# A change to a kernel

A Trainium2 kernel in Tile. Each change is traced through the code before it is run; then its result is given, and at the end why.

## The inputs

From the reference program:

~~~python
kernel_name = 'mk_gnn_preln_d1_gnn_r8_851e41'
_drawn_inputs = setup_inputs
def setup_inputs(seed: int=0):
    np.random.seed(seed)
    _w = jnp.asarray
    def _rec_inputs():
        import jax
        import jax.numpy as jnp
        _gk = jax.random.key(seed)
        x = -0.000202 + 1 * jax.random.normal(jax.random.fold_in(_gk, 1), (12500, 128), jnp.float32)
        src = jax.random.randint(jax.random.fold_in(_gk, 2), (200000,), 0, 12500, jnp.int32)
        dst = jnp.minimum((12500 * jax.random.uniform(jax.random.fold_in(_gk, 3), (200000,)) ** 2.0).astype(jnp.int32), 99999)
        _o = jnp.argsort(dst, stable=True)
        src = src[_o]
        dst = dst[_o]
        edge_attr_64 = 0.000155561 + 1.00019 * jax.random.normal(jax.random.fold_in(_gk, 11), (200000, 64), jnp.float32)
        return (x, src, dst, edge_attr_64)
    x, src, dst, edge_attr_64 = _rec_inputs()
    def _L0_gnn_setup():
        import jax, jax.numpy as jnp
        import numpy as np
        N_NODES, N_EDGES = (6250, 75000)
        NODE_DIM, EDGE_DIM = (128, 64)
        H, HD = (4, 32)
        key = jax.random.key(seed)
        k = jax.random.split(key, 6)
        node_features = jax.random.normal(k[0], (N_NODES, NODE_DIM), jnp.float32)
        edge_indices = jax.random.randint(k[1], (2, N_EDGES), 0, N_NODES, jnp.int32)
        edge_features = jax.random.normal(k[2], (N_EDGES, EDGE_DIM), jnp.float32)
        W_node = jax.random.normal(k[3], (H * HD, NODE_DIM), jnp.float32) / np.sqrt(NODE_DIM).astype(np.float32)
        W_edge = jax.random.normal(k[4], (H * HD, EDGE_DIM), jnp.float32) / np.sqrt(EDGE_DIM).astype(np.float32)
        a = jax.random.normal(k[5], (H, 3 * HD), jnp.float32)
        return {'node_features': node_features, 'edge_indices': edge_indices, 'edge_features': edge_features, 'W_node': W_node, 'W_edge': W_edge, 'a': a}
    _L0_gnn_all = _L0_gnn_setup()
    _L0_gnn_in = {k: v for k, v in _L0_gnn_all.items() if k in ('W_node', 'W_edge', 'a')}
    del _L0_gnn_all
    return {'x': x, 'src': src, 'dst': dst, 'edge_attr_64': edge_attr_64, 'L0_gnn_W_node': _L0_gnn_in['W_node'], 'L0_gnn_W_edge': _L0_gnn_in['W_edge'], 'L0_gnn_a': _L0_gnn_in['a']}
def setup_inputs(seed=0):
    import zlib
    import numpy as np
    out = dict(_drawn_inputs(seed))
    spreads = {}
    factors = {}
    for name, (base, spread) in spreads.items():
        noise = np.random.default_rng([zlib.crc32(name.encode()), seed]).standard_normal(out[name].shape)
        drawn = base * np.exp(spread * noise) if base else spread * noise
        out[name] = jnp.asarray(drawn.astype(out[name].dtype))
    for name, factor in factors.items():
        out[name] = (out[name] * factor).astype(out[name].dtype)
    return out
~~~

## The kernel

This version passes the check below. Parts that the changes do not touch are left out, as marked.

~~~python
from contextlib import ExitStack
import concourse.bass as bass
import concourse.tile as tile
from concourse import mybir
from concourse.masks import make_identity
from concourse._compat import with_exitstack
F32 = mybir.dt.float32
BF16 = mybir.dt.bfloat16
I32 = mybir.dt.int32
AF = mybir.ActivationFunctionType
OP = mybir.AluOpType
AX = mybir.AxisListType
P = 128
H, HD = 4, 32
HW = HD + 1
D = H * HD
EPS = 1e-5
SLOPE = 0.2
LN2 = 0.6931471805599453
R_CNT, R_SRC, ROW = H * HW, H * HW + 1, H * HW + 5
J = 4
GE = J * P
NE = GE - 1
WIN = 96
SPAN = 92
QG = 4
SBG = 16
PIECES = 3
SIDE = PIECES * H
NODE_T = 9
AT_ONCE = 4
RAW, MORE = 4, 2
QUADS = 8
SETS = max(NODE_T, QG * J)
PAD = 1 << 20
def blocks(total, step):
    return [(i, min(step, total - i)) for i in range(0, total, step)]
# ... lines 38 to 56 left out
):
    nc = tc.nc
    NP = x.shape[0]
    G = dst_rows.shape[0]
    NT = NP // P
    assert NT * P == NP >= N + WIN and x.shape[1] == D == P
    consts = ctx.enter_context(tc.tile_pool(name="consts", bufs=1))
    dram = ctx.enter_context(tc.tile_pool(name="dram", bufs=1, space=bass.MemoryType.DRAM))
    table = dram.tile([NP, ROW], F32, name="table")
    side = dram.tile([NP, SIDE], BF16, name="side")
    ident = consts.tile([P, P], F32, name="ident")
    make_identity(nc, ident)
    eps = consts.tile([P, 1], F32, name="eps")
    nc.vector.memset(eps, EPS)
    part = consts.tile([P, 1], F32, name="part")
    nc.gpsimd.iota(part, pattern=[[0, 1]], base=0, channel_multiplier=1,
                   allow_small_or_imprecise_dtypes=True)
    lane = consts.tile([P, WIN], F32, name="lane")
    nc.gpsimd.iota(lane, pattern=[[1, WIN]], base=0, channel_multiplier=0,
                   allow_small_or_imprecise_dtypes=True)
    ones = consts.tile([P, P], F32, name="ones")
    nc.vector.memset(ones, 1.0)
    srci = consts.tile([P, G, J], I32, name="srci")
    slot = consts.tile([P, G, J], F32, name="slot")
    node_at = consts.tile([P, G], F32, name="node_at")
    is_last = consts.tile([P, G, J], BF16, name="is_last")
    base_row = consts.tile([1, G], I32, name="base_row")
    base_side = consts.tile([1, G], I32, name="base_side")
    cont = consts.tile([1, G], F32, name="cont")
    thru = consts.tile([1, G], F32, name="thru")
    flag = consts.tile([1, 1], I32, name="flag")
    quads = blocks(G, QG)
    nq = len(quads)
# ... lines 90 to 93 left out
    ga_all = consts.tile([P, QUADS, QG, J, ROW], F32, name="ga")
    GA, GATHERED = {}, set()
    def gather(q, rows, width, lo, hi):
        g0, m = quads[q]
        ga = GA[q] = ga_all[:, q % QUADS]
        for i in range(lo, hi):
            n = -(-min(E - (g0 + i) * NE + 1, GE) // P)
            if n < J:
                nc.vector.memset(ga[:, i, n:, :], 0.0)
            for j in range(n):
                nc.gpsimd.indirect_dma_start(
                    out=ga[:, i, j, 0:width], out_offset=None, in_=rows,
                    in_offset=bass.IndirectOffsetOnAxis(ap=srci[:, g0 + i, j:j + 1], axis=0))
    def held_gather(q, i, rows, width):
        nc.vector.memset(ga_all[0:1, q % QUADS, i, 0, 0:1], 0.0)
        gather(q, rows, width, i, i + 1)
    def together(*steps):
        steps = list(steps)
        while steps:
            steps = [st for st in steps if next(st, steps) is not steps]
    by_tile = lambda d, t0, T: d.rearrange("(p t) c -> p t c", p=P)[:, t0:t0 + T, :]
    with tc.manual_schedule():
# ... lines 116 to 122 left out
        def gather_early():
            q, i = early.pop(0)
            held_gather(q, i, x, D)
        wcat = consts.tile([P, ROW], F32, name="wcat")
        heads_of = lambda t: t[:, 0:H * HW].rearrange("p (h w) -> p h w", w=HW)
        wblk = consts.tile([P, 2 * H], F32, name="wblk")
        with tc.tile_pool(name="prep", bufs=1) as prep, tc.tile_pool(
            name="prep_ps", bufs=1, space=bass.MemoryType.PSUM
        ) as prep_ps:
            wn = prep.tile([P, D], F32, name="wn")
            nc.scalar.dma_start(wn, w_node)
            we = prep.tile([P, P], F32, name="we")
            nc.scalar.dma_start(we, w_edge2)
            ab = prep.tile([P, 3, H], F32, name="ab")
# ... lines 137 to 140 left out
            ws_ps = prep_ps.tile([P, 2, H], F32, name="ws_ps")
            nc.tensor.matmul(ws_ps, wn, ab[:, 0:2, :], start=True, stop=True)
            we_ps = prep_ps.tile([P, H], F32, name="we_ps")
# ... lines 144 to 150 left out
        def statistics(pool, rows, T):
            assert nc.vector.BN_STATS_DIM == 6
            stats = pool.tile([P, SETS, 6], F32, name="stats")
# ... lines 154 to 158 left out
            both = pool.tile([P, SETS, 2], F32, name="both")
            nc.vector.tensor_tensor(both[:, :T, :], two[:, :, 0, 1:3], two[:, :, 1, 1:3], op=OP.add)
            apart = pool.tile([P, SETS], F32, name="apart")
# ... lines 162 to 165 left out
            rstd = pool.tile([P, SETS], F32, name="rstd")
            nc.scalar.activation(rstd[:, :T], apart[:, :T], AF.Sqrt, bias=eps, scale=1 / D)
            nc.vector.reciprocal(rstd[:, :T], rstd[:, :T])
            shift = pool.tile([P, SETS], F32, name="shift")
# ... lines 170 to 172 left out
        def scaled(to, rows, T, rstd, shift):
            for t in range(T):
                nc.scalar.activation(to[:, t, :], rows[:, t, :], AF.Relu,
                                     bias=shift[:, t:t + 1], scale=rstd[:, t:t + 1])
                if t % 3 == 2 or t == T - 1:
                    yield
        RAWS = {}
        def gathered_inputs(q):
            return GA[q][:, :raws(q)].rearrange("p g j r -> p (g j) r")[:, :, 0:D]
        def raw_statistics(pool, q):
            RAWS[q] = yield from statistics(pool, gathered_inputs(q), raws(q) * J)
        def raw_scaled(q):
            rows = gathered_inputs(q)
            yield from scaled(rows, rows, raws(q) * J, *RAWS.pop(q))
        def several(n, *steps):
            k = 0
            for st in steps:
                for _ in st:
                    k += 1
                    if k % n == 0:
                        yield
        def converted(q, psum, turn_pool, copy):
# ... lines 195 to 197 left out
            def turned_over(i):
                hT_ps = psum.tile([P, 512], F32, name="acc")
                hT_ps = hT_ps.rearrange("p (j e) -> p j e", j=J)
                for j in range(J):
                    nc.tensor.transpose(hT_ps[:, j, :], ga[:, i, j, 0:D], ident)
                hT = turn_pool.tile([P, J, P], F32, name="hT_e", bufs=2)
                copy(hT, hT_ps)
                made.append(hT)
            turned_over(0)
            for i in range(m):
# ... lines 208 to 210 left out
                for k in range(J // 2):
                    row_ps = psum.tile([P, 512], F32, name="acc")
# ... lines 213 to 223 left out
        stay = ctx.enter_context(tc.tile_pool(name="stay", bufs=1))
        raw_pool = ctx.enter_context(tc.tile_pool(name="raw", bufs=2))
        load = ctx.enter_context(tc.tile_pool(name="load", bufs=3))
        EA, DB, PW = {}, {}, {}
        first = stay.tile([1, G], F32, name="first")
        last = stay.tile([1, G], F32, name="last")
        def fetch_edges(q):
            g0, m = quads[q]
            ea = EA[q] = load.tile([P, QG, 2, P], F32, name="ea")
            nc.sync.dma_start(ea[:, :m], edge_t[:, g0:g0 + m])
            db = DB[q] = load.tile([WIN, QG, GE], I32, name="db", bufs=2)
            nc.sync.dma_start(db[:, :m, :], dst.rearrange("(g e) -> g e", e=GE)[g0:g0 + m]
                              .unsqueeze(0).to_broadcast([WIN, m, GE]))
        with tc.tile_pool(name="node", bufs=2) as node, tc.tile_pool(
            name="node_ps", bufs=2, space=bass.MemoryType.PSUM
        ) as node_ps, tc.tile_pool(name="index", bufs=1) as index, tc.tile_pool(
            name="index_ps", bufs=1, space=bass.MemoryType.PSUM
        ) as index_ps:
            di = index.tile([P, G, J], I32, name="di")
            ends_i = index.tile([1, 2, G], I32, name="ends_i")
# ... lines 244 to 246 left out
            def indexed():
                own = index.tile([1, G], F32, name="own")
# ... lines 249 to 252 left out
                yield
                nc.vector.tensor_scalar(base_row, first, float(4 * D), None, op0=OP.mult)
                nc.vector.tensor_scalar(base_side, first, float(2 * SIDE), None, op0=OP.mult)
                nc.vector.memset(cont[:, 0:1], 0.0)
                nc.vector.tensor_tensor(cont[:, 1:G], own[:, 1:G], last[:, 0:G - 1],
# ... lines 258 to 262 left out
                for k, of in enumerate((first, last)):
                    w = index_ps.tile([P, G], F32, name=f"wide{k}")
                    nc.tensor.matmul(w, ones[0:1, :], of, start=True, stop=True)
                    wide_ps.append(w)
                yield
                nc.vector.tensor_scalar(node_at, wide_ps[0], part, None, op0=OP.add)
                yield
                nc.vector.tensor_tensor(slot, di, wide_ps[0].unsqueeze(2).to_broadcast([P, G, J]),
# ... lines 271 to 275 left out
                yield
                nc.vector.tensor_scalar(slot[0:1, :, 0], cont, -1.0, None, op0=OP.add)
                nc.vector.tensor_copy(is_last[0:1, :, 0], thru)
                yield
# ... lines 280 to 283 left out
            XT, HN, MV = {}, {}, {}
            tgt = node.tile([P, NT, H], F32, name="tgt", bufs=1)
            def load_nodes(b):
                if b < len(sets):
                    t0, T = sets[b]
                    XT[b] = node.tile([P, NODE_T, D], F32, name="xt", bufs=5)
                    nc.sync.dma_start(XT[b][:, :T, :], by_tile(x, t0, T))
            def node_statistics(b):
                if b < len(sets):
                    MV[b] = yield from statistics(node, XT[b], sets[b][1])
            def node_scaled(b):
                if b < len(sets):
                    HN[b] = node.tile([P, NODE_T, D], F32, name="hn", bufs=2)
                    yield from scaled(HN[b], XT.pop(b), sets[b][1], *MV.pop(b))
            waiting = []
            def turn_nodes(b, t1, m, row):
                hT_ps = node_ps.tile([P, 512], F32, name="hT_ps")
                hT_ps = hT_ps[:, 0:3 * P].rearrange("p (t e) -> p t e", e=P)
                for t in range(m):
                    nc.tensor.transpose(hT_ps[:, t, :], HN[b][:, t1 + t, :], ident)
                hT = node.tile([P, 3, P], F32, name="hT")
                nc.vector.tensor_copy(hT[:, :m, :], hT_ps[:, :m, :])
                waiting.append((b, t1, m, hT, row))
            def node_values():
                b, t1, m, hT, row = waiting.pop(0)
                row_ps = node_ps.tile([P, 512], F32, name="row_ps")
                row_ps = row_ps[:, 0:3 * 160].rearrange("p (t r) -> p t r", r=160)
                for t in range(m):
                    nc.tensor.matmul(row_ps[:, t, :ROW], hT[:, t, :], wcat, start=True, stop=True)
                nc.scalar.copy(row[:, t1:t1 + m, :], row_ps[:, :m, :ROW])
                t0, T = sets[b]
                if t1 + m < T:
                    return
                one = row[:, :T, 0:H * HW].rearrange("p t (h w) -> p t h w", w=HW)[:, :, :, HD]
                nc.vector.tensor_copy(tgt[:, t0:t0 + T, :], one)
                nc.vector.memset(one, 1.0)
                nc.vector.memset(row[:, :T, R_CNT:R_CNT + 1], 1.0)
                nc.sync.dma_start(by_tile(table, t0, T), row[:, :T, :])
            def pieces():
                tp = node.tile([P, NT, PIECES, H], BF16, name="tp", bufs=1)
                for k in range(PIECES):
                    nc.vector.tensor_copy(tp[:, :, k, :], tgt)
                    if k < PIECES - 1:
                        nc.vector.tensor_tensor(tgt, tgt, tp[:, :, k, :], op=OP.subtract)
                nc.sync.dma_start(side.rearrange("(p t) c -> p (t c)", p=P),
                                  tp.rearrange("p t k h -> p (t k h)"))
# ... lines 330 to 336 left out
            for b, (t0, T) in enumerate(sets):
                load_nodes(b + 4)
                if b >= len(sets) - 3 and b - len(sets) + 3 < min(2, nq):
                    fetch_edges(b - len(sets) + 3)
                row = node.tile([P, NODE_T, ROW], F32, name="row")
                later = node_statistics(b + 2)
                soon = node_scaled(b + 1)
                for t1, m in blocks(T, 3):
                    turn_nodes(b, t1, m, row)
                    if len(waiting) > 1:
                        node_values()
                    next(later, None)
                    next(soon, None)
                    while n_early - len(early) < min(step * n_early // steps + 1, n_early):
                        gather_early()
                    step += 1
                    if 4 <= b < 8:
                        next(index_steps, None)
                    if b >= len(sets) - 5:
                        next(norm_raw, None)
                together(later, soon)
            assert not early
            node_values()
            pieces()
            together(index_steps)
            together(norm_raw)
    per = SBG // QG
    ends = [2, 2], [3, 3, 2, 2, 2, 2]
    amid = max(nq - sum(ends[0]) - sum(ends[1]), 0)
    supers = []
    for m in ends[0] + [n for _, n in blocks(amid, per)] + ends[1]:
        q0 = sum(supers[-1]) if supers else 0
        supers += [(q0, min(m, nq - q0))] if q0 < nq else []
    of_quad = {q: s for s, (q0, m) in enumerate(supers) for q in range(q0, q0 + m)}
    assert sorted(of_quad) == list(range(nq))
    with tc.tile_pool(name="work", bufs=2) as work, \
            tc.tile_pool(name="turned", bufs=1) as turned, \
            tc.tile_pool(name="ps", bufs=1, space=bass.MemoryType.PSUM) as ps:
        XW, LG, AT, U, DR = {}, {}, {}, {}, {}
        const_ps = ps.tile([P, WIN + G + QG * H], F32, name="const_ps")
        lane_ps, node_ps = const_ps[:, 0:WIN], const_ps[:, WIN:WIN + G]
        share_ps = const_ps[0:WIN, WIN + G:].rearrange("p (g h) -> p g h", h=H)
        nc.vector.tensor_copy(lane_ps, lane)
        nc.vector.tensor_copy(node_ps, node_at)
        tops = consts.tile([1, H, len(supers) + 1], F32, name="tops")
        nc.vector.memset(tops, 0.0)
        def groups(s):
            q0, m = supers[s]
            g0 = quads[q0][0]
            return g0, quads[q0 + m - 1][0] + quads[q0 + m - 1][1] - g0
        U8 = mybir.dt.uint8
        def windows(of, size, g, n):
            return nc.values_load_multi_w_load_instructions(
                of[0:1, g:g + n], engines=[mybir.EngineType.SP], min_val=0, max_val=(N - 1) * size,
                skip_runtime_bounds_check_because="a destination's row, and that is a node")[1]
        as_bytes = lambda d: d.bitcast(U8)
        rows_at = lambda d, at, size, rows=SPAN: as_bytes(d.rearrange("n c -> (n c)"))[
            bass.ds(at, rows * size)].rearrange("(n c) -> n c", c=size)
        moved = lambda q: WIN if q >= nq - 2 else SPAN
        def fetch_windows(q):
            g0, m = quads[q]
            pw = PW[q] = load.tile([SPAN, QG, SIDE], BF16, name="pw")
            xw = XW[q] = work.tile([WIN, QG, D], F32, name="xw", bufs=8)
            at = windows(base_side, 2 * SIDE, g0, m)
            for i in range(m):
                nc.sync.dma_start(as_bytes(pw[:, i, :]), rows_at(side, at[i], 2 * SIDE))
            at = windows(base_row, 4 * D, g0, m)
            for i in range(m):
                nc.sync.dma_start(as_bytes(xw[0:moved(q), i, :]), rows_at(x, at[i], 4 * D, moved(q)))
        def fetch(q):
            if q not in EA:
                fetch_edges(q)
            fetch_windows(q)
            if q not in GATHERED:
                GATHERED.add(q)
                gather(q, table, ROW, raws(q), quads[q][1])
        def fetch_rows(s):
            g0, m = groups(s)
            dr = DR[s] = turned.tile([SBG * H, NE + 2], I32, name="dr", bufs=2)
            nc.sync.dma_start(dr[0:H * m, :],
                              dst_rows[g0:g0 + m, :].unsqueeze(0).to_broadcast([H, m, NE + 2]))
        def open_logits(q):
            if q == supers[of_quad[q]][0]:
                fetch_rows(of_quad[q])
            if q + 2 < nq:
                fetch(q + 2)
            AT[q] = work.tile([SPAN, QG, GE], BF16, name="at")
            LG[q] = ps.tile([P, QG, J, PIECES, H], F32, name="lg")
        def logits(q, i):
            g0, m = quads[q]
            if i >= m:
                return
            ea, db, at, lg = EA[q], DB[q], AT[q], LG[q]
            sw = PW[q][:, i, :]
            nc.vector.tensor_tensor(
                at[:, i, :], node_ps[0:SPAN, g0 + i:g0 + i + 1].to_broadcast([SPAN, GE]),
                db[0:SPAN, i, :],
                op=OP.is_equal)
            for w in range(2):
                for j in (2 * w, 2 * w + 1):
                    nc.tensor.matmul(lg[:, i, j].rearrange("p k h -> p (k h)"),
                                     at[:, i, j * P:(j + 1) * P], sw,
                                     start=i + j == 0, stop=False, skip_group_check=True)
                nc.tensor.matmul(lg[:, i, 2 * w:2 * w + 2, 0, :], ea[:, i, w, :], wblk,
                                 start=False, stop=True, skip_group_check=True)
        def add_sources(q):
            s = of_quad[q]
            g0, m = quads[q]
            s0, sm = groups(s)
            if s not in U:
                U[s] = turned.tile([P, J, SBG * H], F32, name="U", bufs=2)
            u = U[s][:, :, 0:sm * H].rearrange("p j (h g) -> p g j h", h=H)[:, g0 - s0:g0 - s0 + m]
            st = work.tile([P, QG, J, H], F32, name="st")
            nc.vector.tensor_reduce(st[:, :m], LG[q][:, :m].rearrange("p g j k h -> p g j h k"),
                                    AX.X, OP.add)
            nc.vector.tensor_tensor(u, st[:, :m], GA[q][:, :m, :, R_SRC:R_SRC + H], op=OP.add)
            for kept in (EA, DB, PW, AT, LG):
                del kept[q]
        class acc_pool:
            @staticmethod
            def tile(shape, dtype, name):
                return ps.tile(shape, dtype, name=name, bufs=3)
        XS = {}
        def run_on(n):
            unread = ps.tile([P, QG, J, PIECES, H], F32, name="lg")
            unread = unread.rearrange("p i j k h -> p (i j k h)")[:, 0:P]
            for _ in range(n):
                nc.tensor.matmul(unread, ident, ones, start=True, stop=True)
        def softmax(s):
            g0, m = groups(s)
            R = m * H
            dr = DR.pop(s)
            kp = turned.tile([SBG * H, GE + 1], F32, name="kp")
            nc.vector.tensor_tensor(kp[:R, 1:GE], dr[:R, 1:NE + 1], dr[:R, 0:NE], op=OP.is_equal)
            nc.vector.memset(kp[:R, GE:GE + 1], 0.0)
            same, same_next = kp[:R, 1:GE], kp[:R, 2:GE + 1]
            flush()
            u = U.pop(s)
            t_ps = ps.tile([SBG * H, GE], F32, name="t_ps")
            for j in range(J):
                nc.tensor.transpose(t_ps[:R, j * P:(j + 1) * P], u[:, j, :R], ident)
            low = turned.tile([P, NE], F32, name="low")
# ... lines 479 to 481 left out
            nc.vector.tensor_tensor(att, att, low[:R], op=OP.max)
            run = turned.tile([SBG * H, GE], F32, name="run")
            nc.vector.memset(run[:R, 0:1], 0.0)
            run_e = run[:R, 1:GE]
            nc.vector.tensor_tensor_scan(run_e, same, att, initial=0.0, op0=OP.mult, op1=OP.max)
            nc.scalar.copy(low[:R], att)
            ex_ps = ps.tile([P, 2 * J * SBG * H], F32, name="ex_ps", bufs=2)
            other = ex_ps[:, J * SBG * H:]
            row_ps = other[0:1, 0:R]
            nc.tensor.matmul(row_ps, run[:R, GE - 1:GE], ident[:R, :R], start=True, stop=True)
            yield
            ends = turned.tile([1, H, SBG + 1], F32, name="ends")
            nc.vector.tensor_copy(ends[:, :, 0], tops[:, :, s])
            for h in range(H):
                nc.vector.tensor_tensor_scan(ends[:, h, 1:m + 1], thru[:, g0:g0 + m],
                                             row_ps[:, h * m:(h + 1) * m], initial=tops[:, h, s:s + 1],
                                             op0=OP.mult, op1=OP.max)
            nc.vector.tensor_copy(tops[:, :, s + 1], ends[:, :, m])
            into = turned.tile([1, SBG * H], F32, name="into")
            nc.vector.tensor_tensor(into[:, :R].rearrange("o (h g) -> o h g", h=H), ends[:, :, 0:m],
                                    cont[:, g0:g0 + m].unsqueeze(1).to_broadcast([1, H, m]), op=OP.mult)
            col_ps = other[0:R, 0:1]
            nc.tensor.matmul(col_ps, into[:, :R], ones[0:1, 0:1], start=True, stop=True)
            if s == len(supers) - 1:
                run_on(8)
            yield
            col = turned.tile([SBG * H, 1], F32, name="col")
            nc.vector.tensor_copy(col[:R], col_ps)
            nc.vector.tensor_tensor_scan(att, same, att, initial=col[:R], op0=OP.mult, op1=OP.max)
            top = att
            nc.vector.tensor_tensor_scan(top[:, ::-1], same_next[:, ::-1], att[:, ::-1],
                                         initial=0.0, op0=OP.mult, op1=OP.max)
            ex = turned.tile([SBG * H, GE], F32, name="ex")
# ... lines 515 to 517 left out
            fac = turned.tile([SBG * H, 1], F32, name="fac")
# ... lines 519 to 521 left out
            diag = turned.tile([SBG * H, SBG * H], F32, name="diag")
            nc.vector.tensor_scalar(diag[:R, :R], ident[:R, :R], fac[:R], None, op0=OP.mult)
            yield
            for j in range(J):
                nc.tensor.transpose(ex_ps[:, j * SBG * H:j * SBG * H + R], ex[:R, j * P:(j + 1) * P],
                                    ident[:R, :R])
            other = acc_pool.tile([P, 512], F32, name="acc")
            fac_ps = other[:, 0:R]
            nc.tensor.matmul(fac_ps, ones[:R, :], diag[:R, :R], start=True, stop=True)
            facs = turned.tile([P, SBG * H], F32, name="facs", bufs=2)
            nc.scalar.copy(facs[:, :R], fac_ps)
            top_ps = other[:, 512 - J * SBG * H:].rearrange("p (j r) -> p j r", j=J)[:, :, 0:R]
            for j in range(J):
                nc.tensor.transpose(top_ps[:, j, :], run[:R, j * P:(j + 1) * P], ident[:R, :R])
            if s == len(supers) - 1:
                run_on(1)
            xs = turned.tile([P, J, SBG * (H + 1)], F32, name="xs", bufs=2)
            nc.vector.memset(xs[:, :, 0:m], 1.0)
            nc.scalar.copy(xs[:, :, m:m + R], top_ps)
            XS[s] = ex_ps[:, 0:J * SBG * H].rearrange("p (j r) -> p j r", j=J), xs, facs
            yield
        begun = []
        state = {}
        def complete():
            division = state.pop("division", None)
            if begun:
                complete_group(*begun.pop())
            if division:
                divide(*division)
        def complete_group(q, i, ga, hot, pt, acc, fc):
            g0, m = quads[q]
            g = g0 + i
            if g:
                before = state["before"]
                nc.vector.tensor_tensor(
                    ga[0:1, i, 0, 0:H * HW].rearrange("p (h w) -> p h w", w=HW),
                    before[WIN:WIN + 1, 0:H * HW].rearrange("p (h w) -> p h w", w=HW),
                    fc.unsqueeze(2).to_broadcast([1, H, HW]), op=OP.mult)
                nc.scalar.copy(ga[0:1, i, 0, R_CNT:R_CNT + 1], before[WIN:WIN + 1, R_CNT:R_CNT + 1])
            nc.tensor.matmul(acc, hot[:, i, 0, :], ga[:, i, 0, :], start=False, stop=True)
            nc.scalar.copy(pt[:, i, :], acc)
            state["before"] = acc
            parts = {nq - 1: (2, 3), nq - 2: (2,), nq - 3: (3,)}.get(q, ())
            if i + 1 in parts or i == m - 1:
                lo = max([k for k in parts if k <= i], default=0)
                den = work.tile([WIN, QG, H], F32, name="den")[0:moved(q)]
                nc.scalar.activation(den[:, lo:i + 1, :], pt[0:moved(q), lo:i + 1, R_SRC:R_SRC + H],
                                     AF.Exp, scale=-1.0)
                state["division"] = q, pt, den, lo, i + 1
        FREE = 2
        HOT, RES = {}, {}
        def marks(q):
            g0, m = quads[q]
            hot = work.tile([P, QG, J, WIN + 1], F32, name="hot", bufs=3)
            nc.scalar.copy(hot[:, :m, :, WIN], is_last[:, g0:g0 + m, :])
            if q >= nq - FREE:
                for i in range(m):
                    for j in range(J):
                        nc.gpsimd.tensor_scalar(hot[:, i, j, 0:WIN], lane, slot[:, g0 + i, j:j + 1],
                                                None, op0=OP.is_equal)
            return hot
        def sums(q):
            g0, m = quads[q]
            s = of_quad[q]
            s0, sm = groups(s)
            ga = GA.pop(q)
            heads = lambda t: t[:, :, 0:sm * H].rearrange("p j (h g) -> p j h g", h=H)
            ex, xs, facs = XS[s]
            fc = facs[WIN:WIN + 1, 0:sm * H].rearrange("p (h g) -> p h g", h=H)
            pt = work.tile([WIN + 1, QG, ROW], F32, name="pt", bufs=3)
            hot = HOT.pop(q) if q in HOT else marks(q)
            beside = xs[:, :, 0:sm * (H + 1)].rearrange("p j (h g) -> p g j h", g=sm)
            nc.scalar.copy(ga[:, :m, :, R_CNT:R_SRC + H], beside[:, g0 - s0:g0 - s0 + m])
            def weigh(i):
                if i < m:
                    val = ga[:, i, :, 0:H * HW].rearrange("p j (h w) -> p j h w", w=HW)
                    weight = heads(ex)[:, :, :, g0 + i - s0]
                    nc.vector.tensor_tensor(
                        val, val, weight.unsqueeze(3).to_broadcast([P, J, H, HW]), op=OP.mult)
            ahead = 1 if q >= nq - 2 else 0
            for i in range(ahead):
                weigh(i)
            for i in range(m):
                g = g0 + i
                if q == nq - 1 - FREE and i == 1:
                    for k in range(FREE):
                        HOT[nq - FREE + k] = marks(nq - FREE + k)
                weigh(i + ahead)
                if q < nq - FREE:
                    nc.vector.tensor_tensor(
                        hot[:, i, :, 0:WIN], lane_ps.unsqueeze(1).to_broadcast([P, J, WIN]),
                        slot[:, g, :].unsqueeze(2).to_broadcast([P, J, WIN]), op=OP.is_equal)
                acc = ps.tile([P, 512], F32, name="acc", bufs=3)[0:WIN + 1, 0:ROW]
                for j in range(1, J):
                    nc.tensor.matmul(acc, hot[:, i, j, :], ga[:, i, j, :], start=j == 1, stop=False)
                complete()
                begun.append((q, i, ga, hot, pt, acc, fc[:, :, g - s0]))
                yield
        def divide(q, pt, den, lo, hi):
            n, R = hi - lo, moved(q)
            xw = XW[q][0:R, lo:hi]
            pt = pt[0:R, lo:hi]
            den = den[:, lo:hi]
            others = work.tile([WIN, QG], F32, name="others")[0:R]
            nc.vector.tensor_scalar(others[:, :n], pt[:, :, R_CNT], -1.0, float(E),
                                    op0=OP.mult, op1=OP.add)
            nc.vector.tensor_tensor(den, den, others[:, :n].unsqueeze(2).to_broadcast([R, n, H]),
                                    op=OP.mult)
            val = pt[:, :, 0:H * HW].rearrange("p g (h w) -> p g h w", w=HW)
            nc.vector.tensor_tensor(den, den, val[:, :, :, HD], op=OP.add)
            nc.vector.reciprocal(share_ps[0:R, :n, :], den)
            if not lo:
                RES[q] = work.tile([WIN, QG, D], F32, name="res")[0:R]
            res = RES[q][:, lo:hi]
            nc.vector.tensor_tensor(
                res[:, :n, :].rearrange("p g (h d) -> p g h d", d=HD), val[:, :, :, 0:HD],
                share_ps[0:R, :n, :].unsqueeze(3).to_broadcast([R, n, H, HD]), op=OP.mult)
            add = nc.gpsimd if q == nq - 2 or q == nq - 3 and lo else nc.vector
            add.tensor_tensor(res[:, :n, :], res[:, :n, :], xw, op=OP.add)
            at = windows(base_row, 4 * D, quads[q][0] + lo, n)
            for i in range(n):
                nc.sync.dma_start(rows_at(out, at[i], 4 * D, R), as_bytes(res[:, i, :]))
        def all_logits(q):
            flush()
            open_logits(q)
            for i in range(QG):
                logits(q, i)
                yield
            state["logits"] = q
        def flush():
            if "logits" in state:
                add_sources(state.pop("logits"))
        def late(q, copy=nc.scalar.copy):
            return [converted(q, acc_pool, work, copy)]
        def normed(q):
            return several(2, raw_statistics(raw_pool, q), raw_scaled(q))
        def checked():
            bad = turned.tile([1, 2, G], F32, name="bad")
            nc.vector.tensor_tensor(bad[:, 0, :], last, first, op=OP.subtract)
            yield
            nc.vector.tensor_scalar(bad[:, 0, :], bad[:, 0, :], float(SPAN - 1), None, op0=OP.is_gt)
            yield
            nc.vector.tensor_tensor(bad[:, 1, 1:G], first[:, 1:G], first[:, 0:G - 1],
                                    op=OP.subtract)
            yield
            nc.vector.tensor_scalar(bad[:, 1, 1:G], bad[:, 1, 1:G], float(SPAN), None, op0=OP.is_gt)
            nc.vector.tensor_scalar(bad[:, 1, 0:1], first[:, G - 1:G], float(N - SPAN), None,
                                    op0=OP.is_lt)
            yield
            fell = turned.tile([P, -(-G // P)], F32, name="fell")
            nc.vector.memset(fell, 0.0)
            for k, (g0, n) in enumerate(blocks(G, P)):
                rows = turned.tile([P, NE + 1], I32, name="rows")
                nc.scalar.dma_start(rows[:n], dst_rows[g0:g0 + n, 0:NE + 1])
                yield
                falls = turned.tile([P, NE], F32, name="low")
# ... lines 678 to 680 left out
            fell_ps = acc_pool.tile([P, 512], F32, name="acc")[0:1, 0:fell.shape[1]]
            nc.tensor.matmul(fell_ps, ones[:, 0:1], fell, start=True, stop=True)
            worst = turned.tile([1, 3], F32, name="worst")
# ... lines 684 to 686 left out
            yield
            nc.vector.tensor_tensor(worst[:, 2:3], worst[:, 0:1], worst[:, 1:2], op=OP.add)
            nc.vector.tensor_scalar(worst[:, 2:3], worst[:, 2:3], 0.5, None, op0=OP.is_gt)
            nc.vector.tensor_copy(flag, worst[:, 2:3])
            yield
        with tc.manual_schedule():
            for q in range(min(2, nq)):
                fetch(q)
            on_vector = nc.vector.tensor_copy
            assert supers[0] == (0, 2) and supers[1] == (2, 2)
            held = [(q, i) for q in range(raw, min(QUADS, nq)) for i in range(raws(q), quads[q][1])]
            GATHERED.update(range(raw, QUADS))
            def some(*numbers):
                for n in numbers:
                    for _ in range(min(n, len(held))):
                        held_gather(*held.pop(0), table, ROW)
                    yield
            together(some(2, 0, 1, 0, 1), *late(0, on_vector), normed(1))
            together(some(1, 0, 1, 0, 1), *late(1, on_vector), all_logits(0), normed(2))
            together(some(0, 0, 1), all_logits(1), raw_statistics(raw_pool, 3))
            check_steps = checked()
            for s, (q0, m) in enumerate(supers):
                ahead = list(range(q0 + m, sum(supers[s + 1]))) if s + 1 < len(supers) else []
                now, ahead = ahead[:1], ahead[1:]
                beside = [sums(q0 - 1)] if s not in (0, 2) else [] if s else late(2) + [raw_scaled(3)]
                beside += late(raw) if s == 1 else []
                if s == len(supers) - 1:
                    for _ in range(2):
                        next(beside[0])
                if not s:
                    beside.insert(0, some(1, 1, 1, 1, 1, len(held)))
                together(*beside, *map(all_logits, now), softmax(s))
                assert not held
                for k in range(m if s == 1 else m - 1):
                    now, ahead = ahead[:1], ahead[1:]
                    together(sums(q0 + k), *map(all_logits, now), *([] if s else [normed(raw)]))
                    if s > 4:
                        next(check_steps, None)
                if s < 2:
                    complete()
                for a in ahead:
                    together(all_logits(a))
                if not s:
                    together(*late(3))
            flush()
            together(check_steps)
            last_sums = sums(nq - 1)
            next(last_sums)
            redo = nc.values_load(flag[0:1, 0:1], min_val=0, max_val=1)
            together(last_sums)
            complete()
            complete()
    with tc.If(redo > 0):
        tile_any_order(tc, x, src, dst, edge_t, table, side, wblk, ident, part, out, by_tile, E)
@with_exitstack
def tile_any_order(ctx, tc, x, src, dst, edge_t, table, side, wblk, ident, part, out, by_tile, E):
    nc = tc.nc
    NP, EP = x.shape[0], src.shape[0]
    NT = NP // P
    pool = ctx.enter_context(tc.tile_pool(name="any", bufs=1))
    psum = ctx.enter_context(tc.tile_pool(name="any_ps", bufs=1, space=bass.MemoryType.PSUM))
    dram = ctx.enter_context(tc.tile_pool(name="any_dram", bufs=1, space=bass.MemoryType.DRAM))
    states = dram.tile([NP + P, ROW], F32, name="states")
    zero = pool.tile([P, 9, ROW], F32, name="zero")
# ... lines 751 to 754 left out
    trash = pool.tile([P, 1], F32, name="trash")
    nc.vector.tensor_scalar(trash, part, float(NP), None, op0=OP.add)
    mid = pool.tile([P, 1], F32, name="mid")
    nc.vector.memset(mid, 63.0 * LN2)
    power = pool.tile([P, 1], F32, name="power")
    nc.scalar.activation(power, part, AF.Exp, bias=mid, scale=-LN2)
    bound = pool.tile([P, 1], F32, name="bound")
    nc.vector.tensor_scalar(bound, power, 2.5, None, op0=OP.mult)
    pairs = edge_t.rearrange("k g w p -> k (g w) p")
    src_c = src.rearrange("(c p o) -> c p o", p=P, o=1)
    dst_c = dst.rearrange("(c p o) -> c p o", p=P, o=1)
    with tc.For_i(0, EP // (2 * P), 1) as pair:
        eT = pool.tile([P, 1, P], F32, name="any_eT")
        nc.sync.dma_start(eT, pairs[:, bass.ds(pair, 1), :])
        lg = psum.tile([P, 2, H], F32, name="any_lg")
        nc.tensor.matmul(lg, eT[:, 0, :], wblk, start=True, stop=True)
        for c in range(2):
            si = pool.tile([P, 1], I32, name="any_si")
            di = pool.tile([P, 1], I32, name="any_di")
            nc.sync.dma_start(si, src_c[bass.ds(pair * 2 + c, 1)].rearrange("c p o -> (c p) o"))
            nc.sync.dma_start(di, dst_c[bass.ds(pair * 2 + c, 1)].rearrange("c p o -> (c p) o"))
            dfl = pool.tile([P, 1], F32, name="any_df")
            nc.vector.tensor_scalar(dfl, di, float(NP - 1), None, op0=OP.min)
            nc.vector.tensor_copy(di, dfl)
            ga = pool.tile([P, ROW], F32, name="any_ga")
            tg = pool.tile([P, SIDE], BF16, name="any_tg")
            st = pool.tile([P, ROW], F32, name="any_st")
# ... lines 782 to 786 left out
            dT = psum.tile([P, P], F32, name="any_dT")
            nc.tensor.transpose(dT, dfl.to_broadcast([P, P]), ident)
            same = pool.tile([P, P], F32, name="any_same")
            nc.vector.tensor_tensor(same, dT, dfl.to_broadcast([P, P]), op=OP.is_equal)
            att = pool.tile([P, H], F32, name="any_att")
# ... lines 792 to 796 left out
            aT = psum.tile([P, H, P], F32, name="any_aT")
            for h in range(H):
                nc.tensor.transpose(aT[:, h, :], att[:, h:h + 1].to_broadcast([P, P]), ident)
            masked = pool.tile([P, H, P], F32, name="any_masked")
            nc.vector.tensor_tensor(masked, aT, same.unsqueeze(1).to_broadcast([P, H, P]), op=OP.mult)
            top = pool.tile([P, H], F32, name="any_top")
# ... lines 803 to 805 left out
            ex = pool.tile([P, 2, H], F32, name="any_ex")
# ... lines 807 to 813 left out
            sums = psum.tile([P, ROW], F32, name="any_sums")
# ... lines 815 to 820 left out
            late = pool.tile([P, 2], F32, name="any_late")
# ... lines 822 to 824 left out
            ati = pool.tile([P, 1], I32, name="any_ati")
# ... lines 826 to 829 left out
    for t0, T in blocks(NT, 9):
        tab = pool.tile([P, 9, ROW], F32, name="any_tab")
        nc.sync.dma_start(tab[:, :T, :], by_tile(states[0:NP], t0, T))
        xt = pool.tile([P, 9, D], F32, name="any_xt")
        nc.sync.dma_start(xt[:, :T, :], by_tile(x, t0, T))
        others = pool.tile([P, 9], F32, name="any_others")
        nc.vector.tensor_scalar(others[:, :T], tab[:, :T, R_CNT], -1.0, float(E),
                                op0=OP.mult, op1=OP.add)
        den = pool.tile([P, 9, H], F32, name="any_den")
# ... lines 839 to 844 left out
        res = pool.tile([P, 9, D], F32, name="any_res")
# ... lines 846 to 850 left out
_INS = ['x', 'src', 'dst', 'edge_attr_64', 'L0_gnn_W_node', 'L0_gnn_W_edge', 'L0_gnn_a']
def laid_out(x, src, dst, edge, w_node, w_edge, a):
    import numpy as np
    N, E = x.shape[0], src.shape[0]
    G = -(-E // NE)
    NP = -(-(N + WIN) // P) * P
    fill = G * NE - E
    def grouped(v, pad):
        v = np.concatenate([v, np.full((fill, *v.shape[1:]), pad, v.dtype)])
        v = v.reshape(G, NE, *v.shape[1:])
        return np.concatenate([np.full((G, 1, *v.shape[2:]), pad, v.dtype), v], 1)
# ... lines 862 to 864 left out
    before = np.concatenate([minus, places[:-1, -1]])
    after = np.concatenate([places[1:, 1], minus])
# ... lines 867 to 887 left out
def kernel(**inputs):
# ... lines 889 to 895 left out
    for name, v in laid_out(*[_np.asarray(inputs[n]) for n in _INS]).items():
        v = _np.ascontiguousarray(v)
        arrays[f"in_{name}_dram"] = v
        args.append(nc.dram_tensor(f"in_{name}_dram", v.shape, _mybir.dt.from_np(v.dtype), kind="ExternalInput").ap())
    N, E = inputs["x"].shape[0], inputs["src"].shape[0]
    args.append(nc.dram_tensor("out_0_dram", arrays["in_x_dram"].shape, _mybir.dt.float32, kind="ExternalOutput").ap())
# ... lines 902 to 906 left out
~~~

## The check

Each version is built for the chip and then run in the instruction-level simulator with its race detector on. The run must end, and the outputs must be finite and agree with the reference within bounds. A version can fail by a data race, a semaphore race, a deadlock, NaN or inf, wrong values, a read of memory that it has not written, or a refusal by the build. The simulator fills memory that was never written with NaN and refuses most reads of bytes that still belong to an earlier tile. Tile gives a tile its slot at its first write; tiles of one tag take their slots in the order in which the code first writes them, while other ready work may be reordered; a deadlock over slots is found when the kernel is built.

## Change 1, to the kernel above

~~~diff
--- before.py
+++ after.py
@@ -540,13 +540,15 @@
             nc.scalar.copy(xs[:, :, m:m + R], top_ps)
             XS[s] = ex_ps[:, 0:J * SBG * H].rearrange("p (j r) -> p j r", j=J), xs, facs
             yield
-        begun = []
+        begun, divisions = [], []
         state = {}
-        def complete():
-            division = state.pop("division", None)
-            if begun:
-                complete_group(*begun.pop())
-            if division:
+        under_way = lambda q: 2 if supers[3][0] <= q < nq - 2 else 1
+        def complete(left=0):
+            due = list(divisions)
+            divisions.clear()
+            while len(begun) > left:
+                complete_group(*begun.pop(0))
+            for division in due:
                 divide(*division)
         def complete_group(q, i, ga, hot, pt, acc, fc):
             g0, m = quads[q]
@@ -555,19 +557,19 @@
                 before = state["before"]
                 nc.vector.tensor_tensor(
                     ga[0:1, i, 0, 0:H * HW].rearrange("p (h w) -> p h w", w=HW),
-                    before[WIN:WIN + 1, 0:H * HW].rearrange("p (h w) -> p h w", w=HW),
+                    before[:, 0:H * HW].rearrange("p (h w) -> p h w", w=HW),
                     fc.unsqueeze(2).to_broadcast([1, H, HW]), op=OP.mult)
-                nc.scalar.copy(ga[0:1, i, 0, R_CNT:R_CNT + 1], before[WIN:WIN + 1, R_CNT:R_CNT + 1])
+                nc.scalar.copy(ga[0:1, i, 0, R_CNT:R_CNT + 1], before[:, R_CNT:R_CNT + 1])
             nc.tensor.matmul(acc, hot[:, i, 0, :], ga[:, i, 0, :], start=False, stop=True)
             nc.scalar.copy(pt[:, i, :], acc)
-            state["before"] = acc
+            state["before"] = pt[WIN:WIN + 1, i, :]
             parts = {nq - 1: (2, 3), nq - 2: (2,), nq - 3: (3,)}.get(q, ())
             if i + 1 in parts or i == m - 1:
                 lo = max([k for k in parts if k <= i], default=0)
                 den = work.tile([WIN, QG, H], F32, name="den")[0:moved(q)]
                 nc.scalar.activation(den[:, lo:i + 1, :], pt[0:moved(q), lo:i + 1, R_SRC:R_SRC + H],
                                      AF.Exp, scale=-1.0)
-                state["division"] = q, pt, den, lo, i + 1
+                divisions.append((q, pt, den, lo, i + 1))
         FREE = 2
         HOT, RES = {}, {}
         def marks(q):
@@ -611,10 +613,12 @@
                     nc.vector.tensor_tensor(
                         hot[:, i, :, 0:WIN], lane_ps.unsqueeze(1).to_broadcast([P, J, WIN]),
                         slot[:, g, :].unsqueeze(2).to_broadcast([P, J, WIN]), op=OP.is_equal)
-                acc = ps.tile([P, 512], F32, name="acc", bufs=3)[0:WIN + 1, 0:ROW]
+                if i % 2 == 0:
+                    bank = ps.tile([P, 512], F32, name="acc", bufs=3)
+                acc = bank[0:WIN + 1, i % 2 * 256:i % 2 * 256 + ROW]
                 for j in range(1, J):
                     nc.tensor.matmul(acc, hot[:, i, j, :], ga[:, i, j, :], start=j == 1, stop=False)
-                complete()
+                complete(under_way(q) - 1)
                 begun.append((q, i, ga, hot, pt, acc, fc[:, :, g - s0]))
                 yield
         def divide(q, pt, den, lo, hi):
~~~

### Trace

1. The hunks, in order.
 - `complete`: `state["division"]` becomes the list `divisions`; a parameter `left` and the depth function `under_way` are added, and `begun` is popped from the front.
 - `complete_group`: `before` becomes `pt[WIN:WIN+1, i, :]`, an SBUF row, where it was the PSUM `acc`; divisions are appended to a list.
 - `sums`: one tile of tag `acc` (three slots, 512 fp32, one bank) now serves two groups, at columns 0 and 256; `complete(under_way(q) - 1)` is called. Affected by lifetime: tags `hot`, `pt`, `den`, `acc`, `facs`.

2. The numbers. E = 200000 and NE = 511 give G = 392, in agreement with `G = -(-E // NE)`. QG = 4 gives nq = 98 full quads, all with m = 4. `amid` is 98 - 4 - 14 = 80, and `supers` starts (0,2), (2,2), (4,4), (8,4), so `supers[3][0]` is 8. `under_way` is 1 for q < 8, 2 for 8 <= q < 96, and 1 for q = 96 and 97. The last supers begin at 94 and 96, two quads each.

3. New operands of `complete_group`. The VectorE multiply reads `before` at partition 96 of SBUF and `fc`, which is `facs[WIN:WIN + 1, ...]`, also partition 96 of SBUF. Two SBUF inputs in one quadrant avoid the cross-quadrant hang that the Trainium skill describes under "VectorE: DVE Perf Modes". The output is partition 0, as before. Who writes the row? `nc.scalar.copy(pt[:, i, :], acc)` writes all 97 partitions one line before `state["before"]` is set, and Tile orders the read after it. Legal and written.

4. Columns. 256 + 137 = 393, below 512, so both groups fit the bank. `bank` is assigned at i = 0 and 2 before it is used at i = 1 and 3. Inside one generator the local survives the yields. Nothing out of bounds.

5. Slots of `acc`. Bank A (groups 0 and 1) is last read when group 1 is completed: at i = 2 with depth 1, at i = 3 with depth 2. Bank B is allocated at i = 2, and the next quad's bank C at its i = 0, after A is finished. So at most two banks are held open, leaving one slot for `acc_pool`. Previously `before` kept an older `acc` alive as well, so pressure falls. Closed.

6. Written bits in the shared bank. For i = 0, j = 1 sends `start=True`, then j = 2 and 3 accumulate, and the j = 0 matmul is left for `complete_group`. At i = 1 the loop `for j in range(1, J)` runs before `complete(...)` even at depth 1, and its j = 1 matmul again has `start=True`, now at column 256 of the same bank. Is group 0 still open then? Yes: it sits in `begun`. By the Trainium skill's "PSUM — Partial Sum Buffer", that flag clears the bits of the whole 2 KiB bank over the written quadrants and leaves the data. Both outputs cover 97 partitions, so all four quadrants are cleared.
 Group 0's closing `nc.tensor.matmul(acc, hot[:, i, 0, :], ga[:, i, 0, :], start=False, stop=True)` then finds clear bits in columns 0 to 136, apart from none set by group 1 at 256 to 392, and overwrites. The sums of j = 1, 2 and 3 are lost for every group with i = 0 or 2, and the carried row 96 is wrong too. If the kernel runs and no check stops it, its values are finite and wrong. Whether a group check exists for matmuls lacking `skip_group_check=True`, and what it would do, no printed line shows.

7. Lifetime of `hot`. The closing matmul reads `hot[:, i, 0, :]`, so a quad's `hot` is held until its group 3 is completed. Its `tile` call gives `bufs=3`. Middle trip, q = 20: at i = 0 `begun` is [(19,2), (19,3)]; one is completed and one stays. At i = 1 (19,3) is completed. Then only hot 20 is held, until hot 21 comes. Two at a time: closed for ordinary quads.

8. The special trip, q = nq - 1 - FREE = 95. `if q == nq - 1 - FREE and i == 1:` calls `marks` for 96 and 97, each of which takes a new `hot`. `under_way(95)` is 2.
 - sums(94), i = 3: `complete(1)` leaves (94,2), then (94,3) is appended.
 - sums(95), i = 0: `begun` is [(94,2), (94,3)]; `complete(1)` finishes (94,2) only; (95,0) is appended.
 - sums(95), i = 1: the `marks` calls come first, ahead of this trip's `complete(1)`.
 At that point hot 94 is needed by (94,3), hot 95 is in use, hot 96 takes the third slot, and hot 97 is a fourth. Could a `complete()` elsewhere retire (94,3) earlier? The only outside call in the loop is `if s < 2: complete()`, and the last super only does `next(beside[0])` twice, which is exactly these trips. Before the change depth 1 retired (94,3) at i = 0, so three slots sufficed.

9. Does the fourth tile merely wait? Its first write is `nc.scalar.copy(hot[:, :m, :, WIN], is_last[...])` on ScalarE. It needs hot 94 released, which needs the closing matmul of (94,3). That matmul reads `ga[0:1, 3, 0, :]`, including the count written by `nc.scalar.copy(ga[0:1, i, 0, R_CNT:R_CNT + 1], ...)`, a later ScalarE instruction in the code. The Trainium skill ("PSUM — Partial Sum Buffer") gives ScalarE's queue as strict FIFO. Under `tc.manual_schedule()`, taken as code order, the copy for hot 97 blocks the copy that would free its slot. Hot 95 and hot 96 cannot be released sooner, because their matmuls come later still. That is a cycle over slots, found at build. Only a scheduler that moves the later ScalarE copy ahead would escape it.

10. Remaining tags. `pt` (three slots): row 3 of quad q is read at q + 1, i = 1, and its division follows at i = 2; two are held. `den` (two slots): at q = 96, i = 0, both (95,2) and (95,3) are completed and make two entries of `divisions`; the next `complete` divides both before another `den` is written, since (96,0) makes none. `facs` (two slots): the last reads of super s - 2 end well before softmax(s) writes its tile. At the end, the two `complete()` calls empty `begun` and then `divisions`. Softmax, checked and converted are partly left out and are not relied on.

11. Weighing. Two faults stand: the slot cycle on `hot` at q = 95, met while the kernel is built, and the cleared written bits, met only in a run. The first comes earlier if code order holds on ScalarE. The second is certain on any schedule that reaches execution. The forecast is a deadlock at build, with wrong values as the next likeliest outcome.

Verdict before the run: it deadlocks (chance of passing: 2 in 100).

### Result

The version deadlocked.

~~~text
DeadlockException: Deadlock detected!
Tile hot_20370 (needed by I-20372, InstTensorScalarPtr from kernel.py::582) is waiting for a slot of tag 'hot' (without tag= or offset=, a tile's tag is its name) of pool 'work' (bufs=3); all of that tag's slots are held by hot_20240, hot_20339, hot_20352.
If the tiles on a line above must be live at the same time, raise bufs= for their tag or give some of them another tag.
  line 906, in kernel: with _tile.TileContext(nc) as tc:
~~~

## Trying a fix

Steps 8 and 9 found it: hot_20370 is quad 97's, and hot_20240, hot_20339, hot_20352 are quads 94, 95, 96. Depth must be one at 95; `bufs=4` would spend SBUF. For step 6's cleared bits, separate banks are one cure; the packed-bank lines are that fault.

~~~diff
--- before.py
+++ after.py
@@ -543,5 +543,5 @@
         begun, divisions = [], []
         state = {}
-        under_way = lambda q: 2 if supers[3][0] <= q < nq - 2 else 1
+        under_way = lambda q: 2 if supers[3][0] <= q < nq - 1 - FREE else 1
         def complete(left=0):
             due = list(divisions)
@@ -614,7 +614,5 @@
                         hot[:, i, :, 0:WIN], lane_ps.unsqueeze(1).to_broadcast([P, J, WIN]),
                         slot[:, g, :].unsqueeze(2).to_broadcast([P, J, WIN]), op=OP.is_equal)
-                if i % 2 == 0:
-                    bank = ps.tile([P, 512], F32, name="acc", bufs=3)
-                acc = bank[0:WIN + 1, i % 2 * 256:i % 2 * 256 + ROW]
+                acc = ps.tile([P, 512], F32, name="acc", bufs=3)[0:WIN + 1, 0:ROW]
                 for j in range(1, J):
                     nc.tensor.matmul(acc, hot[:, i, j, :], ga[:, i, j, :], start=j == 1, stop=False)
~~~

At q = 95, i = 0 `complete(0)` closes (94,3), so `hot` 95, 96 and 97 fit three slots. Each group owns its bank, so no `start=True` clears another's bits. The new risk is `acc`: two groups stay open between steps, leaving one slot for softmax's `other` or `fell_ps`, likely read before their yields. The SBUF row `before` holds no bank, so three should suffice. Chance of passing: 88 in 100.

The patched version gave wrong values.

~~~text
output 0 (12500, 128): relative error 9.212e-02 (under 2e-2 is asked for); farthest at (2988, 14): 1.7472032308578491 for -1.1721640825271606
~~~

### A second try, on top of the first

The run shows the slot deadlock gone; a fault it hid now shows as relative error 9.212e-02 on output 0. `ga_all` is one persistent tile, so `GA` entries eight quads apart share bytes in code order. In a middle super `sums(x)` runs beside `all_logits(x + 5)`, whose opening calls `fetch(x + 7)` and gathers into the slot of x - 1. `sums(x)` steps first, but at i = 0 `complete(under_way(q) - 1)` leaves (x-1,3) open. Its carry and closing matmul follow at i = 1, reading the new quad's rows and overwriting its row 0. Depth one had closed it before the gather. A repair must empty `begun` at i = 0. Depth two stays inside each quad.

~~~diff
--- before.py
+++ after.py
@@ -617,5 +617,5 @@
                 for j in range(1, J):
                     nc.tensor.matmul(acc, hot[:, i, j, :], ga[:, i, j, :], start=j == 1, stop=False)
-                complete(under_way(q) - 1)
+                complete(under_way(q) - 1 if i else 0)
                 begun.append((q, i, ga, hot, pt, acc, fc[:, :, g - s0]))
                 yield
~~~

Every group of x - 1 closes in the first step of `sums(x)`, before its paired logits step gathers into that slot; x's own slot is refilled a round later at the earliest. The closing order and carry chain stay FIFO, and one `den` per ordinary quad still results. `acc` needs no more slots than the last run did. What remains is a third hidden fault, perhaps resting on a left-out line. Chance of passing: 92 in 100.

The patched version passed the check.

The pass bears out the second try: emptying `begun` at i = 0 puts the old reads before the gather. The patched version was not run on a chip. The faults are cured, at the cost of depth two across quads and of two groups per bank. "A repair must empty `begun` at i = 0" is too strong: the gather could move. "Depth must be one at 95" is too strong as well: once `begun` is emptied at i = 0, quad 94's `hot` is released before `marks` even with depth two at 95. So no run shows that the last version needs the `under_way` edit, and none isolates the edit for step 6. `fell_ps` was a guess at left-out lines. That the gather for x + 7 refills group 3 rests on `raws`, whose lines are also left out.

## Why change 1 failed

Two rules decide. The first is the check's rule on slots: a fourth `hot` waits until one of three is released. Here the release depends on `(94,3)`, closed later in the code than the two `marks` calls. Before the change, `complete()` closed it at i = 0 of quad 95.

The second rule is that a tile allocated once has no slots to wait for. `ga_all` comes from `consts`, and `q % QUADS` only picks a part of it, so Tile orders its accesses as the code writes them. A closing matmul written after a refill reads the refill, with no race and no deadlock: only the values are wrong. Before the change, depth one closed the previous quad's last group in the first step of `sums`, which `together` takes before the step of `all_logits` that gathers. Emptying `begun` at i = 0 restores that order and also retires quad 94 before `marks`.

On a chip. The build stops while the instructions are being ordered, so no program exists and nothing reaches a chip.

The trace in hindsight. The forecast of a deadlock was right, and step 8 decided it. Step 9 rested on code order and on ScalarE's copy; the message names the Pool instruction after that copy, so the ScalarE link stays likely. Its doubt whether a scheduler escapes the cycle is settled: it did not. Step 6's shared bank was never run; the patched version gives each group its own `acc` tile. The trace followed the tags with slots and missed `ga_all`, the persistent buffer that the first try's wrong values brought to light, so step 1's list of what lifetime affects and step 11's count of two faults both fall short.

To carry over. When a change completes work one group later, count the tiles that this work still reads at every place that allocates ahead, especially one that takes two slots before the completing call of its trip. Then list the persistent buffers it still reads, and check that each refill comes after the delayed read in code order.
